# Start-of-kernel credits on the semaphores that order the hidden-transpose, down-projection and store stages

A Trainium2 kernel in raw Bass, reviewed for correctness before it was run.

## The reference

~~~python
import numpy as np
import jax
import jax.numpy as jnp
def _softmax(x, axis=-1):
    return jax.nn.softmax(x, axis=axis)
def _gelu(x):
    return jax.nn.gelu(x, approximate=True)
def _silu(x):
    return jax.nn.silu(x)
def _sigmoid(x):
    return jax.nn.sigmoid(x)
def _layernorm(x, axis=-1, eps=1e-05):
    m = jnp.mean(x, axis=axis, keepdims=True)
    v = jnp.var(x, axis=axis, keepdims=True)
    return (x - m) / jnp.sqrt(v + eps)
def _scatter_add(tgt, idx, src, axis=0):
    return tgt.at[idx].add(src)
def _segment_sum(src, seg, n):
    return jax.ops.segment_sum(src, seg, n)
kernel_name = 'mk_flamingo_gated_d1_seqx_r4_60addc'
def setup_inputs(seed: int=0):
    np.random.seed(seed)
    _w = jnp.asarray
    def _rec_inputs():
        import jax
        import jax.numpy as jnp
        _rk = jax.random.key(seed)
        x = 0.5 + 0.2887 * jax.random.normal(jax.random.fold_in(_rk, 1), (4, 512, 512), jnp.float32)
        _lenS = 512 - jax.random.randint(jax.random.fold_in(_rk, 7), (4,), 0, max(1, 512 // 4) + 1, jnp.int32)
        _lenS2 = 512 - jax.random.randint(jax.random.fold_in(_rk, 8), (4,), 0, max(1, 512 // 4) + 1, jnp.int32)
        _ctx_512P = jax.random.normal(jax.random.fold_in(_rk, 11), (4, 16, 128), jnp.float32)
        _ctx_512c = jax.random.dirichlet(jax.random.fold_in(_rk, 511), 0.3 * jnp.ones((16,), jnp.float32), (4, 512))
        _ctx_512t = jnp.einsum('bsk,bkd->bsd', _ctx_512c, _ctx_512P)
        _ctx_512t = _ctx_512t * jax.lax.rsqrt(jnp.mean(jnp.square(_ctx_512t)) + 1e-12) * 0.953939
        ctx_512 = 7.22013e-05 + 1.00017 * (_ctx_512t + 0.3 * jax.random.normal(jax.random.fold_in(_rk, 611), (4, 512, 128), jnp.float32))
        _validS = jnp.arange(512)[None, :] < _lenS[:, None]
        _validS2 = jnp.arange(512)[None, :] < _lenS2[:, None]
        _causal = jnp.tril(jnp.ones((512, 512), dtype=bool))
        mask_SxS2_bk1 = jnp.broadcast_to(_validS2[0:1, :], (512, 512))
        mask_BxS2_bf0 = jnp.logical_not(jnp.ones((4, 512), dtype=bool))
        _g = jax.random.normal(jax.random.fold_in(_rk, 9001), (2, 1), jnp.float32)
        _g = jnp.sign(_g) * jnp.maximum(jnp.abs(_g), 1.0) + (_g == 0) * 1.0
        g_xattn = _g[0]
        g_ffn = _g[1]
        return (x, ctx_512, mask_SxS2_bk1, mask_BxS2_bf0, g_xattn, g_ffn)
    x, ctx_512, mask_SxS2_bk1, mask_BxS2_bf0, g_xattn, g_ffn = _rec_inputs()
    def _L0_xattn_setup():
        import jax, jax.numpy as jnp
        import numpy as np
        B, S, H = (8, 512, 128)
        key = jax.random.key(seed)
        kq, kk, kqc, kwq, kwk = jax.random.split(key, 5)
        q = jax.random.normal(kq, (B, S, H), dtype=jnp.float32)
        k = jax.random.normal(kk, (B, S, H), dtype=jnp.float32)
        qc_score = jax.random.uniform(kqc, (B, S, S), dtype=jnp.float32)
        attn_mask = jnp.triu(jnp.ones((S, S), dtype=bool), k=1)
        key_padding_mask = jnp.zeros((B, S), dtype=bool)
        scale = 1.0 / np.sqrt(H)
        Wq = jax.random.normal(kwq, (H, H), dtype=jnp.float32) * scale
        Wk = jax.random.normal(kwk, (H, H), dtype=jnp.float32) * scale
        bq = jnp.zeros((H,), dtype=jnp.float32)
        bk = jnp.zeros((H,), dtype=jnp.float32)
        return {'q': q, 'k': k, 'attn_mask': attn_mask, 'key_padding_mask': key_padding_mask, 'qc_score': qc_score, 'Wq': Wq, 'bq': bq, 'Wk': Wk, 'bk': bk}
    _L0_xattn_all = _L0_xattn_setup()
    _L0_xattn_in = {k: v for k, v in _L0_xattn_all.items() if k in ('Wq', 'bq', 'Wk', 'bk')}
    del _L0_xattn_all
    def _L0_ffn_setup():
        import jax, jax.numpy as jnp
        import numpy as np
        EPS = 1e-05
        def _quant_weight(w):
            scale = jnp.mean(jnp.abs(w)) + EPS
            wq = jnp.clip(jnp.round(w / scale), -1.0, 1.0)
            return (wq, scale)
        def _quant_act(x):
            s = jnp.max(jnp.abs(x), axis=-1, keepdims=True) / 127.0 + EPS
            xq = jnp.clip(jnp.round(x / s), -128.0, 127.0)
            return (xq, s)
        def _qlinear(x, w):
            wq, ws = _quant_weight(w)
            xq, xs = _quant_act(x)
            y = jnp.einsum('bsi,oi->bso', xq, wq)
            return y * xs * ws
        key = jax.random.key(seed)
        k1, k2, k3, k4 = jax.random.split(key, 4)
        H, I = (512, 2048)
        x = jax.random.normal(k1, (4, 1024, H), dtype=jnp.float32)
        w_gate = jax.random.normal(k2, (I, H), dtype=jnp.float32) * (1.0 / np.sqrt(H))
        w_up = jax.random.normal(k3, (I, H), dtype=jnp.float32) * (1.0 / np.sqrt(H))
        w_down = jax.random.normal(k4, (H, I), dtype=jnp.float32) * (1.0 / np.sqrt(I))
        return {'x': x, 'w_gate': w_gate, 'w_up': w_up, 'w_down': w_down}
    _L0_ffn_all = _L0_ffn_setup()
    _L0_ffn_in = {k: v for k, v in _L0_ffn_all.items() if k in ('w_gate', 'w_up', 'w_down')}
    del _L0_ffn_all
    return {'x': x, 'ctx_512': ctx_512, 'mask_SxS2_bk1': mask_SxS2_bk1, 'mask_BxS2_bf0': mask_BxS2_bf0, 'g_xattn': g_xattn, 'g_ffn': g_ffn, 'L0_xattn_Wq': _L0_xattn_in['Wq'], 'L0_xattn_bq': _L0_xattn_in['bq'], 'L0_xattn_Wk': _L0_xattn_in['Wk'], 'L0_xattn_bk': _L0_xattn_in['bk'], 'L0_ffn_w_gate': _L0_ffn_in['w_gate'], 'L0_ffn_w_up': _L0_ffn_in['w_up'], 'L0_ffn_w_down': _L0_ffn_in['w_down']}
def reference(x, ctx_512, mask_SxS2_bk1, mask_BxS2_bf0, g_xattn, g_ffn, L0_xattn_Wq, L0_xattn_bq, L0_xattn_Wk, L0_xattn_bk, L0_ffn_w_gate, L0_ffn_w_up, L0_ffn_w_down):
    import jax
    import jax.numpy as jnp
    def _L0_xattn_ref(q, k, attn_mask, key_padding_mask, qc_score, Wq, bq, Wk, bk):
        import jax, jax.numpy as jnp
        import numpy as np
        B, S, H = (8, 512, 128)
        qp = jnp.einsum('bsh,oh->bso', q, Wq) + bq
        kp = jnp.einsum('bth,oh->bto', k, Wk) + bk
        scaling = jnp.asarray(float(H) ** (-0.5), dtype=qp.dtype)
        scores = jnp.einsum('bsh,bth->bst', qp, kp) * scaling
        scores = scores * qc_score
        mask = attn_mask[None, :, :] | key_padding_mask[:, None, :]
        scores = jnp.where(mask, -jnp.inf, scores)
        return jax.nn.softmax(scores, axis=-1)
    def _L0_ffn_ref(x, w_gate, w_up, w_down):
        import jax, jax.numpy as jnp
        import numpy as np
        EPS = 1e-05
        def _quant_weight(w):
            scale = jnp.mean(jnp.abs(w)) + EPS
            wq = jnp.clip(jnp.round(w / scale), -1.0, 1.0)
            return (wq, scale)
        def _quant_act(x):
            s = jnp.max(jnp.abs(x), axis=-1, keepdims=True) / 127.0 + EPS
            xq = jnp.clip(jnp.round(x / s), -128.0, 127.0)
            return (xq, s)
        def _qlinear(x, w):
            wq, ws = _quant_weight(w)
            xq, xs = _quant_act(x)
            y = jnp.einsum('bsi,oi->bso', xq, wq)
            return y * xs * ws
        gate = jax.nn.silu(_qlinear(x, w_gate))
        up = _qlinear(x, w_up)
        return _qlinear(gate * up, w_down)
    x = x + jnp.tanh(g_xattn[0]) * _L0_xattn_ref(ctx_512, ctx_512, mask_SxS2_bk1, mask_BxS2_bf0, _layernorm(x, axis=-1), L0_xattn_Wq, L0_xattn_bq, L0_xattn_Wk, L0_xattn_bk)
    x = x + jnp.tanh(g_ffn[0]) * _L0_ffn_ref(_layernorm(x, axis=-1), L0_ffn_w_gate, L0_ffn_w_up, L0_ffn_w_down)
    return x
_drawn_inputs = setup_inputs
def setup_inputs(seed=0):
    import zlib
    import numpy as np
    out = dict(_drawn_inputs(seed))
    spreads = {'L0_xattn_bq': (0.0, 0.793), 'L0_xattn_bk': (0.0, 2.0)}
    factors = {}
    for name, (base, spread) in spreads.items():
        noise = np.random.default_rng([zlib.crc32(name.encode()), seed]).standard_normal(out[name].shape)
        drawn = base * np.exp(spread * noise) if base else spread * noise
        out[name] = jnp.asarray(drawn.astype(out[name].dtype))
    for name, factor in factors.items():
        out[name] = (out[name] * factor).astype(out[name].dtype)
    return out
~~~

## The kernel before

This version passed the check below.

~~~python
from contextlib import ExitStack
import numpy as np
import concourse.bass as bass
from concourse import mybir
F32 = mybir.dt.float32
F16 = mybir.dt.float16
BF16 = mybir.dt.bfloat16
U8 = mybir.dt.uint8
ALU = mybir.AluOpType
ACT = mybir.ActivationFunctionType
AX = mybir.AxisListType
P = 128
B, S, D = 4, 512, 512
H = 128
I = 2048
TILES = S // P
KD = D // P
KI = I // P
NC = I // 512
EPS_LN = 1e-5
EPS_Q = 1e-5
QMAX = 127.0
LOW = 1536.0
ROUND = 1.5 * 2.0 ** 23
MAGIC = ROUND + float(0x6600)
MASKED = -1.5e38
NEG = -3.4028234663852886e38
SCALING = float(H) ** -0.5
def flamingo_block(nc, x, ctxT, attn_mask, pad_mask, g_xattn, g_ffn, wqT, bq, wkT, bk,
                   w_gateT, w_upT, w_downT, out):
    stack = ExitStack()
    with stack:
        def sb(name, shape, dt=F32):
            return stack.enter_context(nc.sbuf_tensor(name, shape, dt))
        def pb(name, shape, dt=F32):
            return stack.enter_context(nc.psum_tensor(name, shape, dt))
        def sem(name):
            return stack.enter_context(nc.semaphore(name))
        stage_a = sb("stage_a", [P, NC, KD * 512])
        stage_b = sb("stage_b", [P, NC, KD * 512])
        gate_w = sb("gate_w", [P, NC, KD, 512], BF16)
        up_w = sb("up_w", [P, NC, KD, 512], BF16)
        down_w = sb("down_w", [P, NC, KD, 512], BF16)
        abs_part = sb("abs_part", [P, 3, NC])
        wscale = sb("wscale", [P, 3])
        wneg = sb("wneg", [P, 3])
        winv = sb("winv", [P, 3])
        wsum = sb("wsum", [P, 3])
        ws127 = sb("ws127", [P, 2])
        tanh_raw = sb("tanh_raw", [P, 2])
        tanh_g = sb("tanh_g", [P, 2])
        down_k = sb("down_k", [P, 1])
        down_t = sb("down_t", [P, 1])
        ones = sb("ones", [P, P])
        ident32 = sb("ident32", [P, P])
        ident = sb("ident", [P, P], F16)
        round_c = sb("round_c", [P, 1])
        magic_c = sb("magic_c", [P, 1])
        halves = sb("halves", [P, 2])
        wq_s = sb("wq_s", [P, H])
        wk_s = sb("wk_s", [P, H])
        bias_s = sb("bias_s", [P, 2])
        bqs = sb("bqs", [P, 1])
        ctx_s = sb("ctx_s", [P, S])
        qT = sb("qT", [P, S])
        kT = sb("kT", [P, S])
        attn_u8 = sb("attn_u8", [P, TILES, S], U8)
        pad_u8 = sb("pad_u8", [P, B, S], U8)
        attn_bias = sb("attn_bias", [P, TILES, S])
        pad_bias = sb("pad_bias", [P, B, S])
        mask_bias = sb("mask_bias", [P, 2, S])
        xa = sb("xa", [P, TILES, D])
        xb = sb("xb", [P, TILES, D])
        xn = sb("xn", [P, 2, D])
        probs = sb("probs", [P, TILES, S])
        st1 = sb("st1", [P, TILES, 6])
        mv1 = sb("mv1", [P, TILES, 2])
        negm1 = sb("negm1", [P, TILES])
        ve1 = sb("ve1", [P, TILES])
        rstd1 = sb("rstd1", [P, TILES])
        mx = sb("mx", [P, TILES])
        negmx = sb("negmx", [P, TILES])
        sums = sb("sums", [P, TILES])
        ssum = sb("ssum", [P, TILES])
        rsum = sb("rsum", [P, TILES])
        rgate = sb("rgate", [P, TILES])
        st2 = sb("st2", [P, TILES, 6])
        mv2 = sb("mv2", [P, 2, 2])
        ve2 = sb("ve2", [P, 2])
        sd2 = sb("sd2", [P, 2, 2])
        xm = sb("xm", [P, 2, D])
        am1 = sb("am1", [P, TILES])
        den1 = sb("den1", [P, TILES])
        rec1 = sb("rec1", [P, TILES])
        ninv1 = sb("ninv1", [P, 2])
        act_scale = sb("act_scale", [P, TILES, 2])
        rec_up = sb("rec_up", [P, TILES])
        xqT = sb("xqT", [P, 2, KD, P], BF16)
        silu_o = sb("silu_o", [P, 2, 512])
        hid = sb("hid", [P, 2, I])
        am2 = sb("am2", [P, TILES])
        den2 = sb("den2", [P, TILES])
        rec2 = sb("rec2", [P, TILES])
        inv2 = sb("inv2", [P, TILES])
        out_scale = sb("out_scale", [P, 2])
        hidT = sb("hidT", [P, KI, P], BF16)
        pG = [pb(f"pG{i}", [P, 512]) for i in range(2)]
        pU = [pb(f"pU{i}", [P, 512]) for i in range(2)]
        pT = [pb(f"pT{i}", [P, 8, P], F16) for i in range(2)]
        pD = pb("pD", [P, 512])
        pA = pb("pA", [P, 512])
        pA16 = pA[:, 0:256].bitcast(F16).rearrange("p (k t) -> p k t", k=KD)
        small_loaded = sem("small_loaded")
        wqk_loaded = sem("wqk_loaded")
        mask_loaded = sem("mask_loaded")
        ctx_loaded = sem("ctx_loaded")
        xa_loaded = [sem(f"xa_loaded{j}") for j in range(TILES)]
        xb_loaded = [sem(f"xb_loaded{j}") for j in range(TILES)]
        w_loaded = [sem(f"w_loaded{n}") for n in range(3 * NC)]
        stored = [sem(f"stored{j}") for j in range(TILES)]
        consts = sem("consts")
        ident_made = sem("ident_made")
        bias_made = sem("bias_made")
        tanh_done = sem("tanh_done")
        bqs_done = sem("bqs_done")
        abs_done = sem("abs_done")
        wsum_done = sem("wsum_done")
        wsum_read = sem("wsum_read")
        wscale_done = sem("wscale_done")
        wrecip_done = sem("wrecip_done")
        w_clipped = sem("w_clipped")
        w_rounded = sem("w_rounded")
        w_ready = sem("w_ready")
        down_k_step = sem("down_k_step")
        q_done = sem("q_done")
        k_done = sem("k_done")
        q_ready = sem("q_ready")
        k_ready = sem("k_ready")
        stats1_part = sem("stats1_part")
        stats1_done = sem("stats1_done")
        pool1_step = sem("pool1_step")
        xn_ready = sem("xn_ready")
        mask_ready = sem("mask_ready")
        score_done = sem("score_done")
        scored = sem("scored")
        masked = sem("masked")
        negmx_ready = sem("negmx_ready")
        exp_done = sem("exp_done")
        rsum_done = sem("rsum_done")
        rgate_ready = sem("rgate_ready")
        x2_ready = sem("x2_ready")
        stats2_part = sem("stats2_part")
        stats2_done = sem("stats2_done")
        pool2_step = sem("pool2_step")
        std_ready = sem("std_ready")
        xm_ready = sem("xm_ready")
        am1_done = sem("am1_done")
        den1_done = sem("den1_done")
        rec1_done = sem("rec1_done")
        ninv1_ready = sem("ninv1_ready")
        scale_ready = sem("scale_ready")
        rec_up_done = sem("rec_up_done")
        xq_ready = sem("xq_ready")
        xT_done = sem("xT_done")
        xqT_ready = sem("xqT_ready")
        gate_done = sem("gate_done")
        up_done = sem("up_done")
        silu_done = sem("silu_done")
        prod_done = sem("prod_done")
        am2_done = sem("am2_done")
        den2_done = sem("den2_done")
        rec2_done = sem("rec2_done")
        inv2_done = sem("inv2_done")
        oscale_done = sem("oscale_done")
        hid_ready = sem("hid_ready")
        hidT_done = sem("hidT_done")
        hidT_ready = sem("hidT_ready")
        down_done = sem("down_done")
        final_ready = sem("final_ready")
        def held(engine, value):
            return value if isinstance(value, int) else engine.snap(engine.to_reg(value))
        stages = [stage_a, stage_b, stage_a]
        ternary = [gate_w, up_w, down_w]
        w_dram = [w_gateT, w_upT, w_downT]
        block = stack.enter_context(nc.Block())
        @block.sync
        def _(sp):
            def load_xa(b, j):
                if not isinstance(b, int) or b > 0:
                    sp.wait_ge(xn_ready, TILES * b - TILES + j + 1)
                sp.dma_start(xa[:, j, :], x[b, j * P:(j + 1) * P, :]).then_inc(xa_loaded[j], 16)
            def load_xb(b, j):
                if not isinstance(b, int) or b > 0:
                    at = held(sp, 16 * b)
                    sp.wait_ge(consts, 5)
                    sp.wait_ge(stored[j], at)
                sp.dma_start(xb[:, j, :], x[b, j * P:(j + 1) * P, :]).then_inc(xb_loaded[j], 16)
            def load_ctx(b):
                if not isinstance(b, int) or b > 0:
                    sp.wait_ge(k_done, b)
                sp.dma_start(ctx_s[:, :], ctxT[b]).then_inc(ctx_loaded, 16)
            def store(b, j):
                at = held(sp, TILES * b + j + 1)
                sp.wait_ge(consts, 5)
                sp.wait_ge(final_ready, at)
                sp.dma_start(out[b, j * P:(j + 1) * P, :], xb[:, j, :]).then_inc(stored[j], 16)
            def load_w(m, n):
                if m == 2:
                    sp.wait_ge(w_ready, n + 1)
                if m < 2:
                    src = w_dram[m].rearrange("(k p) n -> p k n", p=P)[:, :, n * 512:(n + 1) * 512]
                else:
                    src = w_dram[m].rearrange("(n k p) o -> n p k o", p=P, k=KD)[n]
                sp.dma_start(stages[m][:, n, :].rearrange("p (k n) -> p k n", k=KD), src)\
                  .then_inc(w_loaded[NC * m + n], 16)
            sp.dma_start(wq_s[:, :], wqT).then_inc(wqk_loaded, 16)
            sp.dma_start(wk_s[:, :], wkT).then_inc(wqk_loaded, 16)
            load_ctx(0)
            sp.dma_start(bias_s[:, 0:1], bq.rearrange("(p a) -> p a", a=1)).then_inc(small_loaded, 16)
            sp.dma_start(bias_s[:, 1:2], bk.rearrange("(p a) -> p a", a=1)).then_inc(small_loaded, 16)
            sp.dma_start(tanh_raw[:, 0:1], g_xattn.rearrange("(p a) -> p a", a=1).broadcast_to([P, 1]))\
              .then_inc(small_loaded, 16)
            sp.dma_start(tanh_raw[:, 1:2], g_ffn.rearrange("(p a) -> p a", a=1).broadcast_to([P, 1]))\
              .then_inc(small_loaded, 16)
            sp.dma_start(attn_u8[:, :, :], attn_mask.rearrange("(j p) t -> p j t", p=P))\
              .then_inc(mask_loaded, 16)
            sp.dma_start(pad_u8[:, :, :], pad_mask.rearrange("(a b) t -> a b t", a=1).broadcast_to([P, B, S]))\
              .then_inc(mask_loaded, 16)
            for j in range(TILES):
                load_xa(0, j)
            for n in range(NC):
                load_w(0, n)
            for j in range(3):
                load_xb(0, j)
            for n in range(NC):
                load_w(1, n)
            for n in range(NC):
                load_w(2, n)
            with sp.Fori(0, B - 1) as b:
                for j in range(TILES):
                    load_xa(b + 1, j)
                load_ctx(b + 1)
                at = held(sp, 16 * b)
                sp.wait_ge(consts, 5)
                sp.wait_ge(stored[3], at)
                sp.dma_start(xb[:, 3, :], x[b, 3 * P:4 * P, :]).then_inc(xb_loaded[3], 16)
                for j in range(TILES):
                    store(b, j)
                    if j < 3:
                        load_xb(b + 1, j)
            load_xb(B - 1, 3)
            for j in range(TILES):
                store(B - 1, j)
            for j in range(TILES):
                sp.wait_ge(stored[j], 16 * B)
        @block.gpsimd
        def _(pool):
            pool.memset(round_c[:, :], ROUND).then_inc(consts, 1)
            pool.memset(magic_c[:, :], MAGIC).then_inc(consts, 1)
            pool.memset(ones[:, :], 1.0).then_inc(consts, 1)
            pool.memset(halves[:, 0:1], 0.5).then_inc(consts, 1)
            pool.memset(halves[:, 1:2], -0.5).then_inc(consts, 1)
            pool.memset(ident32[:, :], 0.0).then_inc(ident_made, 1)
            pool.wait_ge(ident_made, 1)
            pool.affine_select(out=ident32[:, :], in_=ident32[:, :], compare_op=ALU.not_equal, fill=1.0,
                               base=0, pattern=[[-1, P]], channel_multiplier=1).then_inc(ident_made, 1)
            pool.wait_ge(ident_made, 2)
            pool.tensor_copy(ident[:, :], ident32[:, :]).then_inc(ident_made, 1)
            pool.wait_ge(mask_loaded, 32)
            pool.tensor_scalar(attn_bias[:, :, :], attn_u8[:, :, :], MASKED, 1.0, ALU.mult, ALU.mult)\
                .then_inc(bias_made, 1)
            pool.tensor_scalar(pad_bias[:, :, :], pad_u8[:, :, :], MASKED, 1.0, ALU.mult, ALU.mult)\
                .then_inc(bias_made, 1)
            pool.wait_ge(consts, 5)
            pool.wait_ge(bias_made, 2)
            def norm_x(b, j):
                t = TILES * b + j
                at = held(pool, t + 1)
                pool.wait_ge(consts, 5)
                pool.wait_ge(stats1_done, at)
                pool.tensor_scalar(ve1[:, j:j + 1], mv1[:, j, 1:2], EPS_LN, 1.0, ALU.add, ALU.mult)\
                    .then_inc(pool1_step, 1)
                pool.tensor_scalar(negm1[:, j:j + 1], mv1[:, j, 0:1], -1.0, 0.0, ALU.mult, ALU.add)\
                    .then_inc(pool1_step, 1)
                pool.wait_ge(pool1_step, 3 * t + 2)
                pool.tensor_tensor(rstd1[:, j:j + 1], ve1[:, j:j + 1], halves[:, 1:2], ALU.pow)\
                    .then_inc(pool1_step, 1)
                at = held(pool, 3 * t + 3)
                read = held(pool, t - 1)
                pool.wait_ge(consts, 5)
                pool.wait_ge(pool1_step, at)
                if not isinstance(b, int) or t >= 2:
                    pool.wait_ge(masked, read)
                pool.tensor_scalar(xn[:, j % 2, :], xa[:, j, :], negm1[:, j:j + 1], rstd1[:, j:j + 1],
                                   ALU.add, ALU.mult).then_inc(xn_ready, 1)
                pool.tensor_tensor(mask_bias[:, j % 2, :], attn_bias[:, j, :], pad_bias[:, b, :], ALU.add)\
                    .then_inc(mask_ready, 1)
            def std_x2(b, j):
                t = TILES * b + j
                at = held(pool, t + 1)
                pool.wait_ge(consts, 5)
                pool.wait_ge(stats2_done, at)
                pool.tensor_scalar(ve2[:, j % 2:j % 2 + 1], mv2[:, j % 2, 1:2], EPS_LN, 1.0, ALU.add, ALU.mult)\
                    .then_inc(pool2_step, 1)
                pool.wait_ge(pool2_step, t + 1)
                pool.tensor_tensor(sd2[:, j % 2, :], ve2[:, j % 2:j % 2 + 1].broadcast_to([P, 2]), halves[:, :], ALU.pow)\
                    .then_inc(std_ready, 1)
            for j in range(TILES):
                norm_x(0, j)
            std_x2(0, 0)
            std_x2(0, 1)
            with pool.Fori(0, B - 1) as b:
                std_x2(b, 2)
                norm_x(b + 1, 0)
                norm_x(b + 1, 1)
                std_x2(b, 3)
                norm_x(b + 1, 2)
                norm_x(b + 1, 3)
                std_x2(b + 1, 0)
                std_x2(b + 1, 1)
            std_x2(B - 1, 2)
            std_x2(B - 1, 3)
        @block.scalar
        def _(act):
            def weight_abs(m, n):
                act.wait_ge(w_loaded[NC * m + n], 16)
                act.activation(ternary[m][:, n, :, :].rearrange("p k n -> p (k n)"), stages[m][:, n, :], ACT.Abs,
                               accum_out=abs_part[:, m, n:n + 1]).then_inc(abs_done, 1)
            def weight_round(m, n):
                act.wait_ge(w_clipped, NC * m + n + 1)
                act.activation(stages[m][:, n, :], stages[m][:, n, :], ACT.Identity,
                               scale=winv[:, m:m + 1], bias=round_c[:, :]).then_inc(w_rounded, 1)
            def q_copy(b):
                act.wait_ge(q_done, b + 1)
                act.activation(qT[:, :], pA[:, :], ACT.Identity, scale=SCALING, bias=bqs[:, :]).then_inc(q_ready, 1)
            def k_copy(b):
                act.wait_ge(k_done, b + 1)
                act.activation(kT[:, :], pA[:, :], ACT.Identity, bias=bias_s[:, 1:2]).then_inc(k_ready, 1)
            def exps(b):
                act.wait_ge(negmx_ready, b + 1)
                for j in range(TILES):
                    act.activation(probs[:, j, :], probs[:, j, :], ACT.Exp, bias=negmx[:, j:j + 1],
                                   accum_out=sums[:, j:j + 1]).then_inc(exp_done, 1)
            def centre(b, j):
                t = TILES * b + j
                act.wait_ge(stats2_done, t + 1)
                if not isinstance(b, int) or t >= 2:
                    act.wait_ge(xT_done, t - 1)
                act.activation(xm[:, j % 2, :], xb[:, j, :], ACT.Identity, scale=-1.0,
                               bias=mv2[:, j % 2, 0:1]).then_inc(xm_ready, 1)
            def quantise_x(b, j):
                t = TILES * b + j
                act.wait_ge(ninv1_ready, t + 1)
                act.activation(xm[:, j % 2, :], xm[:, j % 2, :], ACT.Identity,
                               scale=ninv1[:, j % 2:j % 2 + 1], bias=magic_c[:, :]).then_inc(xq_ready, 1)
            def silu(b, j, n):
                t = TILES * b + j
                c = NC * t + n
                act.wait_ge(gate_done, c + 1)
                if n == 0:
                    act.wait_ge(scale_ready, t + 1)
                if not isinstance(b, int) or c >= 2:
                    act.wait_ge(prod_done, c - 1)
                act.activation(silu_o[:, n % 2, :], pG[n % 2][:, :], ACT.Silu,
                               scale=act_scale[:, j, 0:1]).then_inc(silu_done, 1)
            act.wait_ge(small_loaded, 64)
            act.activation(tanh_g[:, :], tanh_raw[:, :], ACT.Tanh).then_inc(tanh_done, 1)
            act.wait_ge(bqs_done, 1)
            q_copy(0)
            k_copy(0)
            for n in range(NC):
                weight_abs(0, n)
            exps(0)
            act.wait_ge(consts, 5)
            act.wait_ge(wrecip_done, 1)
            for n in range(NC):
                weight_round(0, n)
            centre(0, 0)
            quantise_x(0, 0)
            centre(0, 1)
            quantise_x(0, 1)
            for n in range(NC):
                weight_abs(1, n)
            act.wait_ge(wrecip_done, 2)
            weight_round(1, 0)
            for n in range(NC):
                if n < NC - 1:
                    weight_round(1, n + 1)
                silu(0, 0, n)
            for n in range(NC):
                weight_abs(2, n)
            act.wait_ge(wrecip_done, 3)
            for n in range(NC):
                weight_round(2, n)
            def turn(b, last):
                for j in range(TILES):
                    nxt = (b, j + 1) if j < TILES - 1 else (b + 1, 0)
                    quant = (b, j + 2) if j < 2 else (b + 1, j - 2)
                    more = not (last and j == TILES - 1)
                    if more:
                        silu(*nxt, 0)
                    if j == 0 and not last:
                        q_copy(b + 1)
                    if more:
                        silu(*nxt, 1)
                    if j == 0 and not last:
                        k_copy(b + 1)
                    if not last or j < 2:
                        centre(*quant)
                    if more:
                        silu(*nxt, 2)
                    if not last or j < 2:
                        quantise_x(*quant)
                    if more:
                        silu(*nxt, 3)
                    if j == 1 and not last:
                        exps(b + 1)
            with act.Fori(0, B - 1) as b:
                turn(b, False)
            turn(B - 1, True)
        @block.tensor
        def _(pe):
            def weight_sum(m):
                pe.wait_ge(abs_done, NC * (m + 1))
                pe.matmul(pD[:, 0:NC], ones[:, :], abs_part[:, m, :], start=True, stop=True)\
                  .then_inc(wsum_done, 1)
            def project(b, w, ready, done):
                pe.wait_ge(ctx_loaded, 16 * b + 16)
                pe.matmul(pA[:, :], w[:, :], ctx_s[:, :], start=True, stop=True).then_inc(done, 1)
            def scores(b, j):
                pe.matmul(pA[:, :], qT[:, j * P:(j + 1) * P], kT[:, :], start=True, stop=True)\
                  .then_inc(score_done, 1)
            def transpose_x(b, j):
                t = TILES * b + j
                pe.wait_ge(xq_ready, t + 1)
                halves16 = xm[:, j % 2, :].bitcast(F16).rearrange("p (c two) -> p c two", two=2)
                for k in range(KD):
                    ins = pe.transpose(pA16[:, k, :], halves16[:, k * P:(k + 1) * P, 0], ident[:, :])
                ins.then_inc(xT_done, 1)
            def gate_up(b, j, n):
                t = TILES * b + j
                c = NC * t + n
                if n == 0:
                    pe.wait_ge(xqT_ready, t + 1)
                first = isinstance(b, int) and c < 2
                if not first:
                    pe.wait_ge(silu_done, c - 1)
                for k in range(KD):
                    ins = pe.matmul(pG[n % 2][:, :], xqT[:, j % 2, k, :], gate_w[:, n, k, :],
                                    start=k == 0, stop=k == KD - 1)
                ins.then_inc(gate_done, 1)
                if isinstance(b, int) and b == 0 and j == 0:
                    pe.wait_ge(w_ready, NC + n + 1)
                if not first:
                    pe.wait_ge(prod_done, c - 1)
                for k in range(KD):
                    ins = pe.matmul(pU[n % 2][:, :], xqT[:, j % 2, k, :], up_w[:, n, k, :],
                                    start=k == 0, stop=k == KD - 1)
                ins.then_inc(up_done, 1)
            def transpose_hidden(b, j):
                t = TILES * b + j
                pe.wait_ge(hid_ready, t + 1)
                pe.wait_ge(hidT_ready, 2 * t)
                halves16 = hid[:, j % 2, :].bitcast(F16).rearrange("p (c two) -> p c two", two=2)
                for h in range(2):
                    for k in range(8):
                        c0 = (8 * h + k) * P
                        ins = pe.transpose(pT[h][:, k, :], halves16[:, c0:c0 + P, 0], ident[:, :])
                    ins.then_inc(hidT_done, 1)
            def down(b, j):
                t = TILES * b + j
                pe.wait_ge(final_ready, t)
                for h in range(2):
                    pe.wait_ge(hidT_ready, 2 * t + h + 1)
                    for k in range(8 * h, 8 * h + 8):
                        ins = pe.matmul(pD[:, :], hidT[:, k, :], down_w[:, k // KD, k % KD, :],
                                        start=k == 0, stop=k == KI - 1)
                ins.then_inc(down_done, 1)
            pe.wait_ge(consts, 5)
            pe.wait_ge(ident_made, 3)
            pe.wait_ge(wqk_loaded, 32)
            project(0, wq_s, None, q_done)
            pe.wait_ge(q_ready, 1)
            project(0, wk_s, None, k_done)
            pe.wait_ge(k_ready, 1)
            for j in range(TILES):
                if j:
                    pe.wait_ge(scored, j)
                scores(0, j)
            weight_sum(0)
            pe.wait_ge(scored, TILES)
            transpose_x(0, 0)
            pe.wait_ge(xqT_ready, 1)
            transpose_x(0, 1)
            pe.wait_ge(wsum_read, 1)
            weight_sum(1)
            pe.wait_ge(w_ready, NC)
            for n in range(NC):
                gate_up(0, 0, n)
            pe.wait_ge(wsum_read, 2)
            weight_sum(2)
            pe.wait_ge(wsum_read, 3)
            def turn(b, last):
                for j in range(TILES):
                    nxt = (b, j + 1) if j < TILES - 1 else (b + 1, 0)
                    quant = (b, j + 2) if j < 2 else (b + 1, j - 2)
                    more = not (last and j == TILES - 1)
                    a = TILES * (b + 1)
                    if more:
                        gate_up(*nxt, 0)
                    if j == 0 and not last:
                        pe.wait_ge(xqT_ready, TILES * b + 2)
                        project(b + 1, wq_s, None, q_done)
                    if j == 1 and not last:
                        pe.wait_ge(xqT_ready, TILES * b + 3)
                        scores(b + 1, 2)
                    if more:
                        gate_up(*nxt, 1)
                    if j == 0 and not last:
                        pe.wait_ge(q_ready, b + 2)
                        project(b + 1, wk_s, None, k_done)
                    if j == 1 and not last:
                        pe.wait_ge(scored, a + 3)
                        scores(b + 1, 3)
                    transpose_hidden(b, j)
                    if more:
                        gate_up(*nxt, 2)
                    if j == 0 and not last:
                        pe.wait_ge(k_ready, b + 2)
                        scores(b + 1, 0)
                    if more:
                        gate_up(*nxt, 3)
                    if j == 0 and not last:
                        pe.wait_ge(scored, a + 1)
                        scores(b + 1, 1)
                    if not last or j < 2:
                        if j < 2 and not last:
                            pe.wait_ge(scored, a + 2 * j + 2)
                        else:
                            pe.wait_ge(xqT_ready, TILES * b + 2 + j)
                        transpose_x(*quant)
                    if j == 0:
                        pe.wait_ge(w_ready, 3 * NC)
                    down(b, j)
            with pe.Fori(0, B - 1) as b:
                turn(b, False)
            turn(B - 1, True)
        @block.vector
        def _(dve):
            def stats_x(b, j):
                t = TILES * b + j
                dve.wait_ge(xa_loaded[j], 16 * b + 16)
                dve.bn_stats(st1[:, j, :], xa[:, j, :]).then_inc(stats1_part, 1)
                at = held(dve, t + 1)
                dve.wait_ge(consts, 5)
                dve.wait_ge(stats1_part, at)
                dve.bn_aggr(mv1[:, j, :], st1[:, j, :]).then_inc(stats1_done, 1)
            def score(b, j):
                t = TILES * b + j
                dve.wait_ge(score_done, t + 1)
                dve.wait_ge(xn_ready, t + 1)
                dve.tensor_tensor(probs[:, j, :], pA[:, :], xn[:, j % 2, :], ALU.mult).then_inc(scored, 1)
                at = held(dve, t + 1)
                dve.wait_ge(consts, 5)
                dve.wait_ge(scored, at)
                dve.wait_ge(mask_ready, t + 1)
                dve.tensor_tensor_reduce(probs[:, j, :], probs[:, j, :], mask_bias[:, j % 2, :], 1.0, NEG,
                                         ALU.add, ALU.max, mx[:, j:j + 1]).then_inc(masked, 1)
            def negate_max(b):
                dve.wait_ge(masked, TILES * b + TILES)
                dve.wait_ge(exp_done, TILES * b)
                dve.tensor_scalar(negmx[:, :], mx[:, :], -1.0, None, ALU.mult).then_inc(negmx_ready, 1)
            def gate_sums(b):
                dve.wait_ge(exp_done, TILES * b + TILES)
                dve.scalar_tensor_tensor(ssum[:, :], mx[:, :], MASKED / 2, sums[:, :], ALU.is_gt, ALU.mult)\
                   .then_inc(rsum_done, 1)
                dve.wait_ge(rsum_done, 2 * b + 1)
                dve.reciprocal(rsum[:, :], ssum[:, :]).then_inc(rsum_done, 1)
                dve.wait_ge(rsum_done, 2 * b + 2)
                dve.tensor_scalar(rgate[:, :], rsum[:, :], tanh_g[:, 0:1], None, ALU.mult)\
                   .then_inc(rgate_ready, 1)
            def residual1(b, j):
                t = TILES * b + j
                dve.wait_ge(rgate_ready, b + 1)
                dve.wait_ge(xb_loaded[j], 16 * b + 16)
                dve.scalar_tensor_tensor(xb[:, j, :], probs[:, j, :], rgate[:, j:j + 1], xb[:, j, :],
                                         ALU.mult, ALU.add).then_inc(x2_ready, 1)
                dve.wait_ge(x2_ready, t + 1)
                dve.bn_stats(st2[:, j, :], xb[:, j, :]).then_inc(stats2_part, 1)
                at = held(dve, t + 1)
                dve.wait_ge(consts, 5)
                dve.wait_ge(stats2_part, at)
                dve.bn_aggr(mv2[:, j % 2, :], st2[:, j, :]).then_inc(stats2_done, 1)
            def inverse_x(b, j):
                t = TILES * b + j
                dve.wait_ge(xm_ready, t + 1)
                dve.tensor_reduce(am1[:, j:j + 1], xm[:, j % 2, :], AX.X, ALU.max, apply_absolute_value=True)\
                   .then_inc(am1_done, 1)
                dve.wait_ge(am1_done, t + 1)
                dve.wait_ge(std_ready, t + 1)
                dve.scalar_tensor_tensor(den1[:, j:j + 1], sd2[:, j % 2, 0:1], QMAX * EPS_Q, am1[:, j:j + 1],
                                         ALU.mult, ALU.add).then_inc(den1_done, 1)
                dve.wait_ge(den1_done, t + 1)
                dve.reciprocal(rec1[:, j:j + 1], den1[:, j:j + 1]).then_inc(rec1_done, 1)
                dve.wait_ge(rec1_done, t + 1)
                dve.tensor_scalar(ninv1[:, j % 2:j % 2 + 1], rec1[:, j:j + 1], -QMAX, None, ALU.mult)\
                   .then_inc(ninv1_ready, 1)
            def sum_scales(b, j):
                t = TILES * b + j
                dve.tensor_scalar(act_scale[:, j, :], ws127[:, :], den1[:, j:j + 1], sd2[:, j % 2, 1:2],
                                  ALU.mult, ALU.mult).then_inc(scale_ready, 1)
                dve.wait_ge(scale_ready, t + 1)
                dve.reciprocal(rec_up[:, j:j + 1], act_scale[:, j, 1:2]).then_inc(rec_up_done, 1)
            def copy_xT(b, j):
                t = TILES * b + j
                dve.wait_ge(xT_done, t + 1)
                if not isinstance(b, int) or t >= 2:
                    dve.wait_ge(up_done, NC * (t - 1))
                dve.tensor_scalar(xqT[:, j % 2, :, :], pA16, -LOW, None, ALU.add).then_inc(xqT_ready, 1)
            def product(b, j, n):
                t = TILES * b + j
                c = NC * t + n
                dve.wait_ge(up_done, c + 1)
                dve.wait_ge(silu_done, c + 1)
                if n == 0 and (not isinstance(b, int) or t >= 2):
                    dve.wait_ge(hidT_done, 2 * t - 2)
                dve.tensor_tensor(hid[:, j % 2, n * 512:(n + 1) * 512], pU[n % 2][:, :], silu_o[:, n % 2, :],
                                  ALU.mult).then_inc(prod_done, 1)
            def quantise_hidden(b, j):
                t = TILES * b + j
                dve.wait_ge(prod_done, NC * (t + 1))
                dve.tensor_reduce(am2[:, j:j + 1], hid[:, j % 2, :], AX.X, ALU.max, apply_absolute_value=True)\
                   .then_inc(am2_done, 1)
                dve.wait_ge(am2_done, t + 1)
                dve.wait_ge(rec_up_done, t + 1)
                dve.scalar_tensor_tensor(den2[:, j:j + 1], rec_up[:, j:j + 1], QMAX * EPS_Q, am2[:, j:j + 1],
                                         ALU.mult, ALU.add).then_inc(den2_done, 1)
                dve.wait_ge(den2_done, t + 1)
                dve.reciprocal(rec2[:, j:j + 1], den2[:, j:j + 1]).then_inc(rec2_done, 1)
                dve.wait_ge(rec2_done, t + 1)
                dve.tensor_scalar(inv2[:, j:j + 1], rec2[:, j:j + 1], QMAX, None, ALU.mult).then_inc(inv2_done, 1)
                dve.wait_ge(inv2_done, t + 1)
                dve.tensor_scalar(hid[:, j % 2, :], hid[:, j % 2, :], inv2[:, j:j + 1], MAGIC, ALU.mult, ALU.add)\
                   .then_inc(hid_ready, 1)
            def scale_out(b, j):
                dve.tensor_scalar(out_scale[:, j % 2:j % 2 + 1], den2[:, j:j + 1], act_scale[:, j, 1:2],
                                  down_k[:, :], ALU.mult, ALU.mult).then_inc(oscale_done, 1)
            def copy_hiddenT(b, j, h):
                t = TILES * b + j
                dve.wait_ge(hidT_done, 2 * t + h + 1)
                if h == 0:
                    dve.wait_ge(down_done, t)
                dve.tensor_scalar(hidT[:, 8 * h:8 * h + 8, :], pT[h][:, :, :], -LOW, None, ALU.add)\
                   .then_inc(hidT_ready, 1)
            def residual2(b, j):
                t = TILES * b + j
                dve.wait_ge(down_done, t + 1)
                dve.wait_ge(oscale_done, t + 1)
                dve.scalar_tensor_tensor(xb[:, j, :], pD[:, :], out_scale[:, j % 2:j % 2 + 1], xb[:, j, :],
                                         ALU.mult, ALU.add).then_inc(final_ready, 1)
            def weight_scale(m):
                dve.wait_ge(wsum_done, m + 1)
                dve.tensor_reduce(wsum[:, m:m + 1], pD[:, 0:NC], AX.X, ALU.add).then_inc(wsum_read, 1)
                dve.wait_ge(wsum_read, m + 1)
                dve.tensor_scalar(wscale[:, m:m + 1], wsum[:, m:m + 1], 1.0 / (D * I), EPS_Q, ALU.mult, ALU.add)\
                   .then_inc(wscale_done, 1)
                dve.wait_ge(wscale_done, m + 1)
                dve.reciprocal(winv[:, m:m + 1], wscale[:, m:m + 1]).then_inc(wrecip_done, 1)
                dve.tensor_scalar(wneg[:, m:m + 1], wscale[:, m:m + 1], -1.0, None, ALU.mult)\
                   .then_inc(down_k_step, 1)
                dve.wait_ge(down_k_step, m + 1)
            def weight_clip(m, n):
                dve.tensor_scalar(stages[m][:, n, :], stages[m][:, n, :], wscale[:, m:m + 1], wneg[:, m:m + 1],
                                  ALU.min, ALU.max).then_inc(w_clipped, 1)
            def weight_ternary(m, n):
                dve.wait_ge(w_rounded, NC * m + n + 1)
                dve.tensor_scalar(ternary[m][:, n, :, :], stages[m][:, n, :].rearrange("p (k n) -> p k n", k=KD),
                                  -ROUND, None, ALU.add).then_inc(w_ready, 1)
            dve.wait_ge(small_loaded, 64)
            dve.tensor_scalar(bqs[:, :], bias_s[:, 0:1], SCALING, None, ALU.mult).then_inc(bqs_done, 1)
            for j in range(TILES):
                stats_x(0, j)
            for j in range(TILES):
                score(0, j)
            negate_max(0)
            weight_scale(0)
            for n in range(NC):
                weight_clip(0, n)
            dve.wait_ge(tanh_done, 1)
            gate_sums(0)
            residual1(0, 0)
            for n in range(NC):
                weight_ternary(0, n)
            residual1(0, 1)
            inverse_x(0, 0)
            inverse_x(0, 1)
            copy_xT(0, 0)
            copy_xT(0, 1)
            weight_scale(1)
            dve.tensor_scalar(ws127[:, :], wscale[:, 0:2], 1.0 / QMAX, None, ALU.mult).then_inc(down_k_step, 1)
            dve.wait_ge(down_k_step, 3)
            for n in range(NC):
                weight_clip(1, n)
            sum_scales(0, 0)
            sum_scales(0, 1)
            for n in range(NC):
                weight_ternary(1, n)
                if n:
                    product(0, 0, n - 1)
            product(0, 0, NC - 1)
            quantise_hidden(0, 0)
            dve.wait_ge(wsum_done, 3)
            dve.tensor_reduce(wsum[:, 2:3], pD[:, 0:NC], AX.X, ALU.add).then_inc(wsum_read, 1)
            dve.wait_ge(wsum_read, 3)
            dve.tensor_scalar(wscale[:, 2:3], wsum[:, 2:3], 1.0 / (D * I), EPS_Q, ALU.mult, ALU.add)\
               .then_inc(wscale_done, 1)
            dve.wait_ge(wscale_done, 3)
            dve.reciprocal(winv[:, 2:3], wscale[:, 2:3]).then_inc(wrecip_done, 1)
            dve.tensor_scalar(wneg[:, 2:3], wscale[:, 2:3], -1.0, None, ALU.mult).then_inc(down_k_step, 1)
            dve.tensor_scalar(down_t[:, :], wscale[:, 2:3], tanh_g[:, 1:2], None, ALU.mult).then_inc(down_k_step, 1)
            dve.wait_ge(down_k_step, 5)
            dve.tensor_scalar(down_k[:, :], down_t[:, :], 1.0 / QMAX, None, ALU.mult).then_inc(down_k_step, 1)
            dve.wait_ge(down_k_step, 6)
            for n in range(NC):
                weight_clip(2, n)
            for n in range(NC):
                weight_ternary(2, n)
            scale_out(0, 0)
            def turn(b, last):
                for j in range(TILES):
                    nxt = (b, j + 1) if j < TILES - 1 else (b + 1, 0)
                    quant = (b, j + 2) if j < 2 else (b + 1, j - 2)
                    more = not (last and j == TILES - 1)
                    q = not last or j < 2
                    if q:
                        residual1(*quant)
                    if more:
                        product(*nxt, 0)
                    if j == 1 and not last:
                        score(b + 1, 2)
                    if more:
                        product(*nxt, 1)
                    if j == 1 and not last:
                        score(b + 1, 3)
                        negate_max(b + 1)
                    if j == 0 and not last:
                        stats_x(b + 1, 0)
                        stats_x(b + 1, 1)
                    copy_hiddenT(b, j, 0)
                    copy_hiddenT(b, j, 1)
                    if q:
                        inverse_x(*quant)
                        sum_scales(*quant)
                    if more:
                        product(*nxt, 2)
                    if j == 0 and not last:
                        score(b + 1, 0)
                    if more:
                        product(*nxt, 3)
                    if j == 0 and not last:
                        score(b + 1, 1)
                    if q:
                        copy_xT(*quant)
                    if more:
                        quantise_hidden(*nxt)
                        scale_out(*nxt)
                    if j == 0 and not last:
                        stats_x(b + 1, 2)
                        stats_x(b + 1, 3)
                    residual2(b, j)
                    if j == 1 and not last:
                        gate_sums(b + 1)
            with dve.Fori(0, B - 1) as b:
                turn(b, False)
            turn(B - 1, True)
_INS = ["x", "ctx_512", "mask_SxS2_bk1", "mask_BxS2_bf0", "g_xattn", "g_ffn", "L0_xattn_Wq", "L0_xattn_bq",
        "L0_xattn_Wk", "L0_xattn_bk", "L0_ffn_w_gate", "L0_ffn_w_up", "L0_ffn_w_down"]
_TRANSPOSED = ("ctx_512", "L0_xattn_Wq", "L0_xattn_Wk", "L0_ffn_w_gate", "L0_ffn_w_up", "L0_ffn_w_down")
def kernel(**inputs):
    import concourse.bacc as bacc
    from concourse.bass_utils import run_bass_kernel_spmd
    nc = bacc.Bacc("TRN2", target_bir_lowering=False, num_devices=1)
    arrays, args = {}, []
    for name in _INS:
        a = np.asarray(inputs[name])
        if name in _TRANSPOSED:
            a = np.swapaxes(a, -1, -2)
        a = np.ascontiguousarray(a)
        arrays[f"in_{name}"] = a
        args.append(nc.dram_tensor(f"in_{name}", a.shape, mybir.dt.from_np(a.dtype), kind="ExternalInput").ap())
    out = nc.dram_tensor("out", (B, S, D), F32, kind="ExternalOutput").ap()
    x, ctx, am, pm, gx, gf, wq, bq, wk, bk, wg, wu, wd = args
    flamingo_block(nc, x, ctx, am, pm, gx, gf, wq, bq, wk, bk, wg, wu, wd, out)
    r = run_bass_kernel_spmd(nc, [arrays], core_ids=[0])
    return r.results[0]["out"]
~~~

## The change

Inside the rolled batch loop, some waits on the first trip come out as a threshold of zero. The change gives five semaphores (`stored[3]`, `hidT_done`, `down_done`, `hidT_ready`, `final_ready`) one credit at the top of the engine that produces them, and raises every threshold on them by `CREDIT`. Each such wait then has a target of at least one, while its relation to the producing instruction stays as it was. The data path and instruction order are otherwise unchanged.

~~~diff
--- before.py
+++ after.py
@@ -176,8 +176,9 @@
         hidT_done = sem("hidT_done")
         hidT_ready = sem("hidT_ready")
         down_done = sem("down_done")
         final_ready = sem("final_ready")
+        CREDIT = 1
         def held(engine, value):
             return value if isinstance(value, int) else engine.snap(engine.to_reg(value))
         stages = [stage_a, stage_b, stage_a]
         ternary = [gate_w, up_w, down_w]
@@ -190,18 +191,18 @@
                     sp.wait_ge(xn_ready, TILES * b - TILES + j + 1)
                 sp.dma_start(xa[:, j, :], x[b, j * P:(j + 1) * P, :]).then_inc(xa_loaded[j], 16)
             def load_xb(b, j):
                 if not isinstance(b, int) or b > 0:
-                    at = held(sp, 16 * b)
+                    at = held(sp, 16 * b + (CREDIT if j == 3 else 0))
                     sp.wait_ge(consts, 5)
                     sp.wait_ge(stored[j], at)
                 sp.dma_start(xb[:, j, :], x[b, j * P:(j + 1) * P, :]).then_inc(xb_loaded[j], 16)
             def load_ctx(b):
                 if not isinstance(b, int) or b > 0:
                     sp.wait_ge(k_done, b)
                 sp.dma_start(ctx_s[:, :], ctxT[b]).then_inc(ctx_loaded, 16)
             def store(b, j):
-                at = held(sp, TILES * b + j + 1)
+                at = held(sp, TILES * b + j + 1 + CREDIT)
                 sp.wait_ge(consts, 5)
                 sp.wait_ge(final_ready, at)
                 sp.dma_start(out[b, j * P:(j + 1) * P, :], xb[:, j, :]).then_inc(stored[j], 16)
             def load_w(m, n):
@@ -212,8 +213,9 @@
                 else:
                     src = w_dram[m].rearrange("(n k p) o -> n p k o", p=P, k=KD)[n]
                 sp.dma_start(stages[m][:, n, :].rearrange("p (k n) -> p k n", k=KD), src)\
                   .then_inc(w_loaded[NC * m + n], 16)
+            sp.sem_inc(stored[3], CREDIT)
             sp.dma_start(wq_s[:, :], wqT).then_inc(wqk_loaded, 16)
             sp.dma_start(wk_s[:, :], wkT).then_inc(wqk_loaded, 16)
             load_ctx(0)
             sp.dma_start(bias_s[:, 0:1], bq.rearrange("(p a) -> p a", a=1)).then_inc(small_loaded, 16)
@@ -239,9 +241,9 @@
             with sp.Fori(0, B - 1) as b:
                 for j in range(TILES):
                     load_xa(b + 1, j)
                 load_ctx(b + 1)
-                at = held(sp, 16 * b)
+                at = held(sp, 16 * b + CREDIT)
                 sp.wait_ge(consts, 5)
                 sp.wait_ge(stored[3], at)
                 sp.dma_start(xb[:, 3, :], x[b, 3 * P:4 * P, :]).then_inc(xb_loaded[3], 16)
                 for j in range(TILES):
@@ -251,9 +253,9 @@
             load_xb(B - 1, 3)
             for j in range(TILES):
                 store(B - 1, j)
             for j in range(TILES):
-                sp.wait_ge(stored[j], 16 * B)
+                sp.wait_ge(stored[j], 16 * B + (CREDIT if j == 3 else 0))
         @block.gpsimd
         def _(pool):
             pool.memset(round_c[:, :], ROUND).then_inc(consts, 1)
             pool.memset(magic_c[:, :], MAGIC).then_inc(consts, 1)
@@ -459,24 +461,26 @@
                 ins.then_inc(up_done, 1)
             def transpose_hidden(b, j):
                 t = TILES * b + j
                 pe.wait_ge(hid_ready, t + 1)
-                pe.wait_ge(hidT_ready, 2 * t)
+                pe.wait_ge(hidT_ready, 2 * t + CREDIT)
                 halves16 = hid[:, j % 2, :].bitcast(F16).rearrange("p (c two) -> p c two", two=2)
                 for h in range(2):
                     for k in range(8):
                         c0 = (8 * h + k) * P
                         ins = pe.transpose(pT[h][:, k, :], halves16[:, c0:c0 + P, 0], ident[:, :])
                     ins.then_inc(hidT_done, 1)
             def down(b, j):
                 t = TILES * b + j
-                pe.wait_ge(final_ready, t)
+                pe.wait_ge(final_ready, t + CREDIT)
                 for h in range(2):
-                    pe.wait_ge(hidT_ready, 2 * t + h + 1)
+                    pe.wait_ge(hidT_ready, 2 * t + h + 1 + CREDIT)
                     for k in range(8 * h, 8 * h + 8):
                         ins = pe.matmul(pD[:, :], hidT[:, k, :], down_w[:, k // KD, k % KD, :],
                                         start=k == 0, stop=k == KI - 1)
                 ins.then_inc(down_done, 1)
+            pe.sem_inc(hidT_done, CREDIT)
+            pe.sem_inc(down_done, CREDIT)
             pe.wait_ge(consts, 5)
             pe.wait_ge(ident_made, 3)
             pe.wait_ge(wqk_loaded, 32)
             project(0, wq_s, None, q_done)
@@ -622,9 +626,9 @@
                 c = NC * t + n
                 dve.wait_ge(up_done, c + 1)
                 dve.wait_ge(silu_done, c + 1)
                 if n == 0 and (not isinstance(b, int) or t >= 2):
-                    dve.wait_ge(hidT_done, 2 * t - 2)
+                    dve.wait_ge(hidT_done, 2 * t - 2 + CREDIT)
                 dve.tensor_tensor(hid[:, j % 2, n * 512:(n + 1) * 512], pU[n % 2][:, :], silu_o[:, n % 2, :],
                                   ALU.mult).then_inc(prod_done, 1)
             def quantise_hidden(b, j):
                 t = TILES * b + j
@@ -646,16 +650,16 @@
                 dve.tensor_scalar(out_scale[:, j % 2:j % 2 + 1], den2[:, j:j + 1], act_scale[:, j, 1:2],
                                   down_k[:, :], ALU.mult, ALU.mult).then_inc(oscale_done, 1)
             def copy_hiddenT(b, j, h):
                 t = TILES * b + j
-                dve.wait_ge(hidT_done, 2 * t + h + 1)
+                dve.wait_ge(hidT_done, 2 * t + h + 1 + CREDIT)
                 if h == 0:
-                    dve.wait_ge(down_done, t)
+                    dve.wait_ge(down_done, t + CREDIT)
                 dve.tensor_scalar(hidT[:, 8 * h:8 * h + 8, :], pT[h][:, :, :], -LOW, None, ALU.add)\
                    .then_inc(hidT_ready, 1)
             def residual2(b, j):
                 t = TILES * b + j
-                dve.wait_ge(down_done, t + 1)
+                dve.wait_ge(down_done, t + 1 + CREDIT)
                 dve.wait_ge(oscale_done, t + 1)
                 dve.scalar_tensor_tensor(xb[:, j, :], pD[:, :], out_scale[:, j % 2:j % 2 + 1], xb[:, j, :],
                                          ALU.mult, ALU.add).then_inc(final_ready, 1)
             def weight_scale(m):
@@ -675,8 +679,10 @@
             def weight_ternary(m, n):
                 dve.wait_ge(w_rounded, NC * m + n + 1)
                 dve.tensor_scalar(ternary[m][:, n, :, :], stages[m][:, n, :].rearrange("p (k n) -> p k n", k=KD),
                                   -ROUND, None, ALU.add).then_inc(w_ready, 1)
+            dve.sem_inc(hidT_ready, CREDIT)
+            dve.sem_inc(final_ready, CREDIT)
             dve.wait_ge(small_loaded, 64)
             dve.tensor_scalar(bqs[:, :], bias_s[:, 0:1], SCALING, None, ALU.mult).then_inc(bqs_done, 1)
             for j in range(TILES):
                 stats_x(0, j)
~~~

## The check

The check is the build for the chip, then a run in the instruction-level simulator with its race detector on. The run must end, and the outputs must be finite and agree with the reference within bounds. The ways it can end:

A. it passes
B. a data race: two accesses to the same memory (SBUF, PSUM or DRAM) that nothing orders, a PSUM bank conflict among them
C. a semaphore race: a wait that different increments can meet, or an increment or clear that is not ordered with a wait and can change what the wait sees
D. deadlock or hang: instructions wait on each other for ever, whether the build finds the cycle, the simulator stops, or the run times out
E. NaN or inf turns up in an output or on the way
F. wrong values: finite, but they differ from the reference by more than the check allows
G. a read of memory that was never written or still holds another tile's data, or an access out of bounds
H. the build refuses the kernel: no space, an operand or instruction that the hardware rules do not allow, or a check of the builder such as low-precision accumulation
I. the chip stops the program with an error

## The review, before the run

The change touches only semaphore values. Tiles, shapes, PSUM banks and arithmetic are as in the version that passed. The risks are a missed wait, a credit that arrives late or out of order, and a credit on a DMA semaphore.

**Every use of the five semaphores**
- `hidT_done`: PE credit plus 2 per tile over 16 tiles, 33 in all. The last wait is `copy_hiddenT` at t=15, h=1: 30+1+1+1 = 33. `product` at t=1 waits for 1, the credit alone, as it formerly waited for 0. At t=2 it waits for 3, the credit plus both halves of tile 0, which last used that `hid` slot. Right.
- `hidT_ready`: DVE credit plus 32 = 33. `transpose_hidden` waits for 2t+1, so all earlier copies are out of `pT`. `down` waits for 2t+h+2, ending at 33. Right.
- `down_done`: PE credit plus 16 = 17. `residual2` at t=15 waits for 17. `copy_hiddenT` with h=0 waits for t+1, so `hidT` is overwritten only after the previous `down`. Right.
- `final_ready`: DVE credit plus 16 = 17. `store(3,3)` waits for 12+3+1+1 = 17. `down` waits for t+1, so `residual2` has read `pD` for all t earlier tiles. Right.
- `stored[3]`: credit plus 4×16 = 65. The loop waits for 16b+1, giving 1, 17 and 33. `load_xb(B-1, 3)` waits for 49, and the closing wait is 65. `stored[0..2]` get no credit, and the conditional `CREDIT if j == 3 else 0` matches that.

No wait on these five is left at its old threshold. A missed one would fire one increment early and become a data race.

**Arrival of credits.** `pe.sem_inc` stands before PE's first wait, `dve.sem_inc` before `small_loaded`, and `sp.sem_inc` before the first DMA. No credit sits behind a wait that needs it, so no cycle is added.

**Order among increments.** The Trainium skill's page "PSUM — Partial Sum Buffer" warns that a sequencer increment placed after engine work can fire before that work completes. Here the credit comes first in each stream. It precedes the dispatch of every engine increment on the same semaphore, so early firing cannot let it stand in for a later completion. Each of the four compute semaphores has one producing engine. A threshold of 1 is met by the credit, and a threshold of k+1 by the credit plus exactly k completions.

**The DMA semaphore, least trusted.** `sp.sem_inc(stored[3], CREDIT)` mixes a sequencer increment with DMA completions. The skill's page "DMA: Bandwidth & Descriptors" asks for a dedicated semaphore that is zero at first DMA use and is waited at multiples of 16. This departs from that.

By arithmetic it holds. SP adds the credit before it issues any store. The wait for 1 comes before `store(0, 3)`. The wait for 17 needs all 16 completion increments, because 1+15 = 16 falls short. SP passes that wait before issuing the next store on the same semaphore, so two stores never share the count. A checker that forbids mixed producers could still object.

**Other places**
- Registers: `held(sp, 16 * b + CREDIT)` and the other sums are affine in `b`, like those already used. The existing `consts` waits are kept.
- Reuse of `xb[:, 3, :]`: on trip 0 nothing has been stored, and the credit lets the first load go, as the zero threshold did. Later loads wait for the complete previous store.
- PSUM: `pT`, `pD` and `pA` have the same users in the same order. Shifting producer and threshold together removes no edge.
- Numerics, masks, initialisation and SBUF space: untouched. No semaphore is added.
- `sem_inc` is a new call here. Its availability on SP, PE and DVE is assumed, and it is the main build risk.

Chances: A 0.71, B 0.03, C 0.14, D 0.03, E 0.005, F 0.01, G 0.005, H 0.06, I 0.01.

Forecast: A.

## The result

The version passed the check.

## Which parts matter

Each of these was run through the same check:

- the change without its part at lines 463 to 474 (from `pe.wait_ge(hidT_ready, 2 * t)`) of the kernel before: failed with a data race ("RaceCondition: Single-core race (core 0) / READ(hidT) without proper synchronization with prior op WRITE(hidT) which is DVE instruction #491, but this READ is only synchronized with DVE instructions through #490. / Prior Instruction I-2312 : DVE TensorScalarPtr wait:S[down_done]>=15 out=[dt.bfloat16@hidT_set:[[2048, 128], [1, 1024]]] in=[dt.float16@pT0_set:[[1024, 128], [1, 1024]], -1536] op0=AluOpType.add reverse0=False op1=AluOpType.bypass reverse1=False apply_transpose=False is_tensor_scalar_addr=False is_scalar_tensor_tensor=False is_tensor_tensor_sc")
- the change without its part at lines 479 to 626 (from `pe.wait_ge(consts, 5)`) of the kernel before: deadlocked ("DeadlockException: Deadlock detected! / simulate(): machine quiescent with 13 timeline(s) still parked — deadlock: /   core 0 I-154: parked on SemWait { wait: SyncWait { sync_type: semaphore, id: 186, ant_name: Some("final_ready"), wait_mode: sem_ge_reg, wait_value: None, wait_reg: Some("SP_SP_tmp_147_snap_149") }, receive_overhead_ns: 0 }")
- the change without its part at lines 650 to 679 (from `dve.wait_ge(hidT_done, 2 * t + h + 1)`) of the kernel before: read memory that it had not written, or went out of bounds ("RuntimeError: Attempt to read data for psum tensor pT0 (id: 5) accessed memory that's uninitialized")

## Why

The version holds because each of the five counters runs one ahead from the start, and every wait on it is one higher. The three runs with a part left out show what follows when only part of this holds.

**Waits without the shift: PE side.** With lines 463 to 474 as before, `dve.sem_inc(hidT_ready, CREDIT)` still ran, but `down` waited for 2t+h+1. The reported write is a copy out of `pT0`, so h=0, that waits for `down_done` >= 15. In that run the wait is t+1, which gives t=14: b=3, j=2, in the straight-line last turn.

`down(3, 2)` with h=0 then waits for 29. The credit plus the 28 copies of tiles 0 to 13 already meet that, so the 29th copy is not required.

Nothing else on PE covers it. The latest wait on DVE work before that `down` is `prod_done` >= 62 in `gate_up(3, 3, 3)`. It reaches `product(3, 3, 1)`, the last compute operation on DVE before the copy. This fits "only synchronized with DVE instructions through #490", though the numbering itself is not shown.

In the full version the wait is `2 * t + h + 1 + CREDIT` = 30, so that copy is required.

**Shifted waits without the credit: PE's increments.** With lines 479 to 626 as before, `down_done` and `hidT_done` start at zero, and the wait in `product` is back at 2t-2, while `copy_hiddenT` keeps its raised thresholds. On DVE, `copy_hiddenT(0, 0, 0)` stands before `score(1, 0)`. On PE, `pe.wait_ge(scored, a + 1)` stands before `down(0, 0)`.

The copy waits for `down_done` >= 1, which only `down(0, 0)` can supply. PE is held before that `down` by `scored` >= 5, which needs `score(1, 0)`, behind the copy. Past that point `down(0, 0)` would also need the copy itself, through `hidT_ready` >= 2.

The printed waiter, SP on `final_ready`, is a victim. By count it is `store(0, 0)`, waiting for 2 with only the credit present. The cycle is derived by counting; the other twelve parked timelines are not printed.

**Waits and credits both missing: DVE side.** With lines 650 to 679 as before, `copy_hiddenT(0, 0, 0)` waits for `hidT_done` >= 1, and PE's credit meets that. Meanwhile `transpose_hidden(0, 0)` waits for `hidT_ready` >= 1, and with no DVE credit only that copy can supply it. The read of `pT0` therefore comes before any write, which matches the tool's message.

**Store path.** `final_ready` ends at 17, and `store(3, 3)` waits for 17. `stored[3]` starts at 1, so reloading slot 3 needs 1, 17, 33 and 49, and the last wait is 65. A threshold of 17 cannot be met by the credit plus 15 of a store's 16 increments. SP passes each of these waits before it issues the next store on that semaphore. Leaving out the SP parts was not run. By count, SP waits on `final_ready` at their old values would let a store start one residual early.

**Placement.** Each credit is the first instruction on its semaphore in the producer's stream, ahead of any wait that needs it. The pass shows that the builder and race detector accept `sem_inc` beside completion increments, the DMA semaphore included.

**Why t=14.** At tiles 0 to 13, `transpose_x(*quant)` stands before `down` on PE and waits for `xq_ready`, which follows `ninv1_ready` from `inverse_x(*quant)`, and that stands behind both copies on DVE. The last turn has no such step at j=2, so there the copy is ordered by `hidT_ready` alone.

**Not settled.** The runs do not show any need for the credits: the version before passed with zero thresholds.

## On a chip

The pass does not show how a chip treats `stored[3]`, which takes a sequencer increment before DMA completions and is then waited at 16b+1. The Trainium skill's page "DMA: Bandwidth & Descriptors" asks for a dedicated semaphore that is zero at first DMA use and is waited at multiples of 16. The code's counts hold by arithmetic, but nothing shown ran on a chip.

## The review in hindsight

The forecast was right. The deciding step was the complete list of waits on the five semaphores with their final counts (33, 33, 17, 17, 65), together with "No wait on these five is left at its old threshold." The check that every credit comes before any wait that needs it closed the deadlock side.

One statement needs a limit: a missed wait "would fire one increment early and become a data race". That is what the run reported for PE's waits, at a tile where nothing else orders the copy; where another wait orders the same work, no race need follow. The other two runs left out credits as well, so they do not test that statement. With the DVE part left out, the copy released early read `pT0` before anything had written it, because the missing `hidT_ready` credit also held back the transposes. With PE's credits left out, the result was a deadlock. The review noted that the credits add no cycle, but did not work out that raised thresholds without a credit create one at tile 0.

The doubts about a mixed producer on `stored[3]` and about `sem_inc` as a builder call were fair to raise. No line shown could close them; the pass did, as far as the check goes.

## What to carry to other kernels

When a change offsets a semaphore, list every increment and every wait on it across all engines, and check that both moved by the same amount. The runs show three outcomes of a partial shift: an initial credit with unshifted waits gave a data race at a tile where no other wait ordered the copy, shifted waits without the credit gave a deadlock, and a mix across two semaphores read memory before its first write. On a semaphore of compute increments, put the credit first in the producer's stream, since the skill's page "PSUM — Partial Sum Buffer" says a sequencer increment is no sign that earlier engine work has completed. Do not take the credit on `stored[3]` as a model: the DMA page cited above wants a DMA semaphore at zero at its first DMA use.
